# A change to a kernel

A Trainium2 kernel in Tile for eight cores. Each change is traced through the code before it is run; then its result is given, and at the end why.

## The inputs

From the reference program:

~~~python
kernel_name = 'mk_recurrent_d1_jaxref_r8_d59457'
~~~

The reference program's inputs, by name, type and shape, before any split over the cores:

~~~text
L0_attn_x: bfloat16 [4, 1024, 256]
L0_attn_l_q1: bfloat16 [8]
L0_attn_l_k1: bfloat16 [8]
L0_attn_l_q2: bfloat16 [8]
L0_attn_l_k2: bfloat16 [8]
L0_attn_wq: bfloat16 [512, 256]
L0_attn_wk: bfloat16 [512, 256]
L0_attn_wv: bfloat16 [256, 256]
L0_attn_wo: bfloat16 [256, 256]
L0_ffn_router_weight: bfloat16 [8, 256]
L0_ffn_router_bias: bfloat16 [8]
L0_ffn_gate_up_proj: bfloat16 [8, 256, 512]
L0_ffn_gate_up_proj_bias: bfloat16 [8, 512]
L0_ffn_down_proj: bfloat16 [8, 256, 256]
L0_ffn_down_proj_bias: bfloat16 [8, 256]
~~~

## The kernel

This version passes the check below. Lines that stand in the diff are not repeated here, as marked.

~~~python
import math
from contextlib import ExitStack
import ml_dtypes
import numpy as np
import concourse.bass as bass
import concourse.tile as tile
from concourse import mybir
from concourse.kernels.custom_comms.mesh import tile_mesh_allgather_device
BF = mybir.dt.bfloat16
F16 = mybir.dt.float16
F32 = mybir.dt.float32
I32 = mybir.dt.int32
ALU = mybir.AluOpType
AF = mybir.ActivationFunctionType
AX = mybir.AxisListType
L_INIT = 0.8 - 0.6 * math.exp(-0.3)
SCALE = 1.0 / math.sqrt(32.0)
T7 = math.tanh(0.851 * 7.0)
RSQRT_MAGIC = 0x5F3759DF
Y_LO, Y_HI = 1e-29, 1e32
def input_shard_spec():
    return {"L0_attn_x": (("core_a", "core_b"), None, None)}
def _consts():
    ident = np.eye(128, dtype=np.float32)
    tris, nats, natf = [], [], []
    for par in (0, 1):
        kg = np.arange(128)
        qg = 2 * np.arange(64) + par
        vis = kg[:, None] <= qg[None, :]
        tris.append(np.concatenate([vis, vis], 1).astype(np.float32))
        nats.append(np.concatenate([np.where(vis.T, 0.0, -1e30)] * 2, 0).astype(np.float32))
        vf = np.arange(256)[None, :] <= (2 * np.arange(128) + par)[:, None]
        natf.append(np.where(vf, 0.0, -1e30).astype(np.float32))
    return ident, np.stack(tris), np.stack(nats), np.stack(natf)
def _rsqrt(nc, pool, y, v, shape, tag, iters):
    a = pool.tile(shape, F32, name=f"{tag}_a", tag=f"{tag}_a")
    nc.vector.tensor_scalar(y.bitcast(I32), v.bitcast(I32), -0.5, float(RSQRT_MAGIC), ALU.mult, ALU.add)
    for _ in range(iters):
        nc.vector.scalar_tensor_tensor(a[:], y, -0.5, y, ALU.mult, ALU.mult)
        nc.vector.tensor_tensor(a[:], a[:], v, ALU.mult)
        nc.vector.scalar_tensor_tensor(y, a[:], 1.5, y, ALU.add, ALU.mult)
def kernel(tc, ins, outs):
    nc = tc.nc
    V, A, G, PE, SP = nc.vector, nc.scalar, nc.gpsimd, nc.tensor, nc.sync
    ident_np, tri_np, nat_np, natf_np = _consts()
    bf = ml_dtypes.bfloat16
    c_ident = nc.inline_tensor(ident_np.astype(bf), name="c_ident")
    c_tri = nc.inline_tensor(tri_np.astype(bf), name="c_tri")
    c_nat = nc.inline_tensor(nat_np.astype(bf), name="c_nat")
    c_natf = nc.inline_tensor(natf_np.astype(bf), name="c_natf")
    x_in = ins["L0_attn_x"]
    out = outs[0]
    with ExitStack() as es:
        cp = es.enter_context(tc.tile_pool(name="cp", bufs=1))
        wk = es.enter_context(tc.tile_pool(name="wk", bufs=2))
        ps_sc = es.enter_context(tc.tile_pool(name="ps_sc", bufs=2, space=bass.MemoryType.PSUM))
        ps_1 = es.enter_context(tc.tile_pool(name="ps_1", bufs=1, space=bass.MemoryType.PSUM))
        dp = es.enter_context(tc.tile_pool(name="dp", bufs=1, space=bass.MemoryType.DRAM))
        def sc_tile():
            return ps_sc.tile([128, 2, 512], F32, name="sc", tag="sc")
        junk = cp.tile([128, 512], BF, name="junk")
        V.memset(junk[:], 0.0)
        jk = cp.tile([128, 1], F32, name="jk")
        V.memset(jk[:], 1.0)
        eps = cp.tile([128, 1], F32, name="eps")
        V.memset(eps[:], 1e-5)
        A.activation(jk[:], jk[:], AF.Sqrt)
        def warm(n):
# ... lines 69 to 75 stand in the diff
            SP.dma_start(xs[:, 2 * i:2 * i + 2], xv[:, 2 * i:2 * i + 2])
        ident = cp.tile([128, 128], BF, name="ident")
        A.dma_start(ident[:], c_ident[:, :])
        wq_n = cp.tile([128, 4, 256], BF, name="wq_n")
        wk_n = cp.tile([128, 4, 256], BF, name="wk_n")
        wv_n = cp.tile([128, 2, 256], BF, name="wv_n")
        wo_n = cp.tile([128, 2, 256], BF, name="wo_n")
        A.dma_start(wq_n[:], ins["L0_attn_wq"].rearrange("(t p) d -> p t d", p=128))
        A.dma_start(wk_n[:], ins["L0_attn_wk"].rearrange("(t p) d -> p t d", p=128))
        A.dma_start(wv_n[:], ins["L0_attn_wv"].rearrange("(t p) d -> p t d", p=128))
        par = SP.partition_id() & 1
        parv = V.partition_id() & 1
        nat = cp.tile([128, 128], BF, name="nat")
        tri = cp.tile([128, 128], BF, name="tri")
        SP.dma_start(nat[:], c_nat[bass.ds(par, 1)].rearrange("o p c -> (o p) c"))
        SP.dma_start(tri[:], c_tri[bass.ds(par, 1)].rearrange("o p c -> (o p) c"))
        rw_n = cp.tile([8, 256], BF, name="rw_n")
        SP.dma_start(rw_n[:], ins["L0_ffn_router_weight"][:, :])
        rb = cp.tile([8, 1], BF, name="rb")
        SP.dma_start(rb[:], ins["L0_ffn_router_bias"][:].unsqueeze(1))
        gu_in, dn_in = ins["L0_ffn_gate_up_proj"], ins["L0_ffn_down_proj"]
        gw = cp.tile([128, 8, 2, 512], BF, name="gw", tag="big")
        gb = cp.tile([128, 8, 512], BF, name="gb")
        dw = cp.tile([128, 8, 2, 256], BF, name="dw")
        gwm = cp.tile([128, 8, 2, 512], F16, name="gwm")
        gub = cp.tile([8, 512], BF, name="gub")
        gu16 = cp.tile([8, 512], F16, name="gu16")
        SP.dma_start(gub[:], ins["L0_ffn_gate_up_proj_bias"][:, :])
        gud = dp.tile([8, 512], F16, name="gud")
        G.tensor_copy(gu16[:, 0:512:2], gub[:, 0:512:2])
        G.tensor_scalar(gu16[:, 1:512:2], gub[:, 1:512:2], 1.0, None, ALU.add)
        SP.dma_start(gud[:], gu16[:])
        for e0 in (0, 2, 4, 6):
            es_ = slice(e0, e0 + 2)
            SP.dma_start(gb[:, es_], gu_in[e0:e0 + 2, 127, :].unsqueeze(0).to_broadcast([128, 2, 512]))
            SP.dma_start(gw[:, es_], gu_in[e0:e0 + 2].rearrange("e (h p) c -> p e h c", p=128))
            if e0 == 0:
                SP.dma_start(gwm[127:128, :, 0, :], gud[:].unsqueeze(0))
            SP.dma_start(dw[:, es_], dn_in[e0:e0 + 2].rearrange("e (h p) c -> p e h c", p=128))
            if e0 == 0:
                dnb = cp.tile([8, 256], BF, name="dnb")
                SP.dma_start(dnb[:], ins["L0_ffn_down_proj_bias"][:, :])
                lv = cp.tile([128, 4, 8], BF, name="lv")
                for i, n in enumerate(["L0_attn_l_q1", "L0_attn_l_k1", "L0_attn_l_q2", "L0_attn_l_k2"]):
                    SP.dma_start(lv[:, i], ins[n][:].partition_broadcast(128))
            if e0 == 2:
                SP.dma_start(wo_n[:], ins["L0_attn_wo"].rearrange("(t p) d -> p t d", p=128))
        xo = cp.tile([128, 4, 256], BF, name="xo")
        SP.dma_start(xo[:], x_in[0].rearrange("(m p two) d -> two p m d", m=4, two=2)[bass.ds(par, 1)].rearrange("o p m d -> (o p) m d"))
        natf = cp.tile([128, 256], BF, name="natf")
        SP.dma_start(natf[:], c_natf[bass.ds(par, 1)].rearrange("o p c -> (o p) c"))
        id16 = cp.tile([128, 128], F16, name="id16")
        G.tensor_copy(id16[:], ident[:])
        P0 = cp.tile([128, 16, 256], BF, name="P0")
        vv = cp.tile([128, 8, 8, 33], F16, name="vv")
        G.memset(vv[:, :, :, 32:33], 1.0)
        onesc = cp.tile([128, 128], F32, name="onesc")
        G.memset(onesc[:], -1.6 * SCALE / (128.0 * 8.0))
# ... lines 134 to 151 stand in the diff
        ve = cp.tile([128, 8], F32, name="ve")
        xn = cp.tile([128, 8, 256], F16, name="xn")
        xnT = cp.tile([128, 2, 8, 128], F16, name="xnT")
        xoT = cp.tile([128, 2, 512], F16, name="xoT")
        xoM = cp.tile([128, 2, 512], F16, name="xoM")
# ... lines 157 to 230 stand in the diff
            pb = psb[:].bitcast(BF).rearrange("p a b -> p (a b)").rearrange("p (g c q) -> p g c q", g=16, c=2)
            for r in range(4):
                for u in range(2):
                    PE.transpose(pb[:, 2 * r + u].rearrange("p c q -> p (c q)"), pn[:, r, u, :], ident[:])
            for c in range(2):
                V.tensor_copy(P0[:, :, 128:192].rearrange("p (u c r) q -> p c r u q", u=2, c=2)[:, c], pb[:, 0:8, c, :].rearrange("p (r u) q -> p r u q", u=2))
        def moe_weights(e, eng):
            for h, n in ((0, 127), (1, 128)):
                eng.tensor_tensor(gwm[0:n, e, h], gw[0:n, e, h], gb[0:n, e], ALU.subtract)
        gate = cp.tile([128, 4, 256], F16, name="gate")
        W = cp.tile([128, 8, 512], F16, name="W")
        wT = cp.tile([8, 512], F16, name="wT")
        dnb2 = cp.tile([8, 256], BF, name="dnb2")
        rwT = cp.tile([128, 2, 8], F16, name="rwT")
        wd = dp.tile([8, 512], F16, name="wd")
        def router_weights():
            rwm = cp.tile([8, 256], F16, name="rwm")
            rwf = cp.tile([8, 1], F32, name="rwf")
            G.tensor_copy(rwf[:], rw_n[:, 127:128])
            G.tensor_scalar(rwm[:], rw_n[:], rwf[:], None, ALU.subtract)
            G.tensor_copy(rwm[:, 127:128], rb[:])
            psr = ps_1.tile([128, 512], F32, name="psU", tag="psU")
            prv = psr[:].bitcast(F16)
            for h in range(2):
# ... lines 255 to 292 stand in the diff
            for dst, off in ((G_, 0), (U_, 1)):
                for m in range(2):
                    cols = bass.ds(256 * m + off, 128, 2)
                    for h in range(2):
                        PE.matmul(dst[:, m, :], gwm[:, e, h, cols], xoM[:, h, 256 * c:256 * c + 256], start=h == 0, stop=h == 1)
            th = wk.tile([128, 2, 256], F16, name="th")
            A.activation(th[:], G_[:], AF.Tanh, scale=0.851)
            V.tensor_scalar(th[:], th[:], T7, 1.0, ALU.min, ALU.add)
            gl = wk.tile([128, 2, 256], F16, name="gl")
            V.scalar_tensor_tensor(gl[:], G_[:], 7.0, th[:], ALU.min, ALU.mult)
            uc = wk.tile([128, 2, 256], F16, name="uc")
            V.tensor_scalar(uc[:], U_[:], 8.0, -6.0, ALU.min, ALU.max)
            uw = wk.tile([128, 2, 256], F16, name="uw")
# ... lines 306 to 314 stand in the diff
            th = wk.tile([128, 2, 256], F32, name="sth")
# ... lines 316 to 328 stand in the diff
            Pr[m] = [cp.tile([128, 2, 256 * (m + 1)], BF, name=f"P{m}_{i}") for i in range(NR)]
            for tl in Pr[m]:
                G.memset(tl[:, :, 0:64], 0.0)
        cnt = {1: 0, 2: 0, 3: 0}
        def pair_scores(m, pr):
            t, r0 = pr // 2, 2 * (pr % 2)
            if m == 0:
                P = P0[:, 2 * pr:2 * pr + 2, :]
            else:
                P = Pr[m][cnt[m] % NR]
                cnt[m] += 1
                P = P[:]
            order = [2 * m + 1, 2 * m] + list(range(2 * m))
            nb = (len(order) + 3) // 4
            for b in range(nb):
                blk = order[4 * b:4 * b + 4]
                ps = sc_tile()
                for i, j in enumerate(blk):
                    for r2 in range(2):
                        r = r0 + r2
                        lo = 64 if (j == 2 * m + 1 or m == 0) else 0
                        PE.matmul(ps[:, r2, 128 * i + lo:128 * i + 128], kT[32 * r:32 * r + 32, t, 128 * j:128 * j + 128],
                                  qT[32 * r:32 * r + 32, t, 128 * m + lo:128 * m + 128], start=True, stop=True, tile_position=(32 * r, 0))
                if m == 0:
                    A.activation(P.rearrange("p r (b x) -> p r b x", b=2)[:, :, :, 64:128], ps[:, :, 0:256].rearrange("p r (b x) -> p r b x", b=2)[:, :, :, 64:128], AF.Exp, bias=cb[:], scale=SCALE)
                    V.tensor_tensor(P[:, :, 64:128], P[:, :, 64:128], tri[:, 0:64].unsqueeze(1).to_broadcast([128, 2, 64]), ALU.mult)
                else:
                    lo = 64 if b == 0 else 0
                    n = 128 * len(blk)
                    A.activation(P[:, :, 512 * b + lo:512 * b + n], ps[:, :, lo:n], AF.Exp, bias=cb[:], scale=SCALE)
                    if b == 0:
                        V.tensor_tensor(P[:, :, 64:192], P[:, :, 64:192], tri[:].unsqueeze(1).to_broadcast([128, 2, 128]), ALU.mult)
            return P, order
        def pair_av(av, P, order, pr):
            for r2 in range(2):
                hv = (2 * pr + r2) % 8
                for i, j in enumerate(order):
                    PE.matmul(av[:, hv, :], P[:, r2, 128 * i:128 * i + 128], vv[:, j, hv, :], start=i == 0, stop=i == len(order) - 1)
# ... lines 367 to 373 stand in the diff
            le = cp.tile([128, 2], F32, name="le")
            V.tensor_tensor(lp[:], lv[:, 0:4:2], lv[:, 1:4:2], ALU.mult)
# ... lines 376 to 388 stand in the diff
                o2 = wk.tile([128, 8, 32], F32, name="o2")
                V.tensor_tensor(o2[:], av[:, :, 0:32], rs[:].unsqueeze(2).to_broadcast([128, 8, 32]), ALU.mult)
                V.tensor_tensor(om[:], om[:], o2[:], ALU.add)
            return om
        def attn_out(m, om):
            sq = wk.tile([128, 64, 4], F32, name="sq")
            omf = om[:].rearrange("p h d -> p (h d)")
            G.tensor_tensor(sq[:].rearrange("p g k -> p (g k)"), omf, omf, ALU.mult)
            ms = wk.tile([128, 64], F32, name="ms")
            V.tensor_reduce(ms[:], sq[:], AX.X, ALU.add)
            V.tensor_scalar(ms[:], ms[:], 0.25, 1e-6, ALU.mult, ALU.add)
            rr = wk.tile([128, 64], F32, name="rr")
            _rsqrt(nc, wk, rr[:], ms[:], [128, 64], "rms", 2)
            on = wk.tile([128, 64, 4], F16, name="on")
            V.tensor_tensor(on[:], omf.rearrange("p (g k) -> p g k", k=4), rr[:].unsqueeze(2).to_broadcast([128, 64, 4]), ALU.mult)
            pst = ps_1.tile([128, 8, 33], F32, name="psA", tag="psA")
            ptv = pst[:].rearrange("p a b -> p (a b)").bitcast(F16)
            onf = on[:].rearrange("p g k -> p (g k)")
            for h in range(2):
                PE.transpose(ptv[:, 128 * h:128 * h + 128], onf[:, 128 * h:128 * h + 128], id16[:])
            oT = wk.tile([128, 2, 128], F16, name="oT")
            V.tensor_copy(oT[:].rearrange("p a b -> p (a b)"), ptv[:, 0:256])
# ... lines 411 to 429 stand in the diff
            for half in range(2):
                av = ps_1.tile([128, 8, 33], F32, name="psA", tag="psA")
                for hv in range(8):
                    g = 8 * half + hv
                    t, r = g // 4, g % 4
                    ps = sc_tile()
                    pf = ps[:].rearrange("p a b -> p (a b)")
                    for j in range(nb):
                        PE.matmul(pf[:, 128 * j:128 * j + 128], qT[32 * r:32 * r + 32, t, 128 * m:128 * m + 128],
                                  kT[32 * r:32 * r + 32, t, 128 * j:128 * j + 128], start=True, stop=True, tile_position=(32 * r, 0))
                    fs = sm[:].rearrange("p a b c -> p (a b c)")
                    if m:
                        V.tensor_copy(fs[:, 0:256 * m], pf[:, 0:256 * m])
                    V.tensor_tensor(fs[:, 256 * m:256 * m + 256], pf[:, 256 * m:256 * m + 256], natf[:], ALU.add)
                    fm = wk.tile([128, 1], F32, name="fm")
                    V.tensor_reduce(fm[:], fs[:, 0:128 * nb], AX.X, ALU.max)
                    V.tensor_scalar(fs[:, 0:128 * nb], fs[:, 0:128 * nb], fm[:], None, ALU.subtract)
                    fp = pn[:].rearrange("p a b c -> p (a b c)")
                    A.activation(fp[:, 0:128 * nb], fs[:, 0:128 * nb], AF.Exp, scale=SCALE)
                    pst = sc_tile()
                    ptb = pst[:].bitcast(BF).rearrange("p a b -> p (a b)")
                    for j in range(nb):
                        PE.transpose(ptb[:, 128 * j:128 * j + 128], fp[:, 128 * j:128 * j + 128], ident[:])
                    ft = Pr[3][0][:, 0, :]
# ... lines 454 to 460 stand in the diff
        ov = out.rearrange("b (m p two) d -> m p b two d", m=4, two=2)
        def finish(ms):
            ms_ = slice(ms[0], ms[-1] + 1)
            for m in ms:
                tmp = wk.tile([128, 256], F16, name="tmp")
                V.tensor_tensor(tmp[:], satt[:, m], gate[:, m], ALU.mult)
                V.tensor_tensor(send[:, m, :], tmp[:], xo[:, m, :], ALU.add)
            with tc.collective(replica_groups=[list(range(8))], shared_outs=[every[:, m] for m in ms], sems=len(ms)) as cc:
                for i, m in enumerate(ms):
                    cc.remote_dma_broadcast_einops(every[:, m], send[:, m], remote_sem=cc.sems[i], repeat="R p f -> S p R f")
                for i, m in enumerate(ms):
                    cc.wait_inc(cc.sems[i], 16, acquire=[every[:, m]])
            for m in ms:
                SP.dma_start(ov[m], every[:, m].rearrange("p (b two) d -> p b two d", two=2))
        def guard(ms):
            n = len(ms)
            ok = wk.tile([128, 16 * n], F32, name="ok")
            okn = wk.tile([128, 1], F32, name="okn")
            flag = wk.tile([1, 1], I32, name="flag")
            Yf = Y[:, ms[0]:ms[-1] + 1].rearrange("p m u h -> p (m u h)")
            V.tensor_scalar(ok[:], Yf, Y_LO, None, ALU.is_ge)
            V.scalar_tensor_tensor(ok[:], Yf, Y_HI, ok[:], ALU.is_le, ALU.mult)
            V.tensor_reduce(okn[:], ok[:], AX.X, ALU.add)
            psf = ps_1.tile([128, 8, 33], F32, name="psA", tag="psA")
            PE.matmul(psf[0:1, 0, 0:1], okn[:], ones[:, 0:1], start=True, stop=True)
            V.tensor_copy(flag[:], psf[0:1, 0, 0:1])
            cnt_ok = nc.values_load(flag[0:1, 0:1], min_val=0, max_val=2048 * n)
            with tc.If(cnt_ok < 2048 * n, preferred_fallthrough_block=False):
                for m in ms:
                    attn_tile_exact(m)
        moe = moe_gen()
        state = {"w": 0.0, "r": 0}
        def advance(w, per, off, top):
            state["w"] += w
# ... lines 495 to 528 stand in the diff
        finish((2, 3))
~~~

## The check

Each version is built for the chip and then run in the instruction-level simulator with its race detector on. The run must end, and the outputs must be finite and agree with the reference within bounds. A version can fail by a data race, a semaphore race, a deadlock, NaN or inf, wrong values, a read of memory that it has not written, or a refusal by the build. The simulator fills memory that was never written with NaN and refuses most reads of bytes that still belong to an earlier tile. Tile gives a tile its slot at its first write; tiles of one tag take their slots in the order in which the code first writes them, while other ready work may be reordered; a deadlock over slots is found when the kernel is built.

## Change 1, to the kernel above

~~~diff
--- before.py
+++ after.py
@@ -69,7 +69,6 @@
             ps = ps_1.tile([128, 512], F32, name="psA", tag="psA")
             for _ in range(n):
                 PE.matmul(ps[:], junk[:, 0:128], junk[:], start=True, stop=True)
-        warm(8)
         xv = x_in[0].rearrange("(j p) d -> p j d", p=128)
         xs = cp.tile([128, 8, 256], BF, name="xs")
         for i in range(4):
@@ -134,18 +133,16 @@
         ones = cp.tile([128, 128], F32, name="ones")
         G.memset(ones[:], 1.0)
         G.memset(P0[:, :, 0:64], 0.0)
-        def transpose_weight(src, nt, name, scale=None):
-            dst = cp.tile([128, 2, nt * 128], F16 if scale else BF, name=name)
-            for h in range(2):
-                ps = sc_tile()
-                pv = ps[:].bitcast(BF).rearrange("p a b -> p (a b)")
-                for t in range(nt):
-                    PE.transpose(pv[:, t * 128:(t + 1) * 128], src[:, t, h * 128:(h + 1) * 128], ident[:])
-                A.activation(dst[:, h, :], pv[:, 0:nt * 128], AF.Copy, scale=scale or 1.0)
-            return dst
-        wqT = transpose_weight(wq_n, 4, "wqT")
-        wkT = transpose_weight(wk_n, 4, "wkT")
-        wvT = transpose_weight(wv_n, 2, "wvT")
+        def weight_to_psum(src, nt, h):
+            ps = sc_tile()
+            pv = ps[:].bitcast(BF).rearrange("p a b -> p (a b)")
+            for t in range(nt):
+                PE.transpose(pv[:, t * 128:(t + 1) * 128], src[:, t, h * 128:(h + 1) * 128], ident[:])
+            return pv
+        wqT = cp.tile([128, 2, 512], BF, name="wqT")
+        wkT = cp.tile([128, 2, 512], BF, name="wkT")
+        wvT = cp.tile([128, 2, 256], BF, name="wvT")
+        woT = cp.tile([128, 2, 256], F16, name="woT")
         st = cp.tile([128, 8, 6], F32, name="st")
         mv = cp.tile([128, 8, 2], F32, name="mv")
         rstd = cp.tile([128, 8], F32, name="rstd")
@@ -157,74 +154,126 @@
         G.memset(xoM[96:128, 0, :], 1.0)
         kT = cp.tile([128, 4, 1024], F16, name="kT")
         qT = cp.tile([128, 4, 512], F16, name="qT")
-        def ln_half(half):
-            js = range(4 * half, 4 * half + 4)
-            sl = slice(4 * half, 4 * half + 4)
-            hs = slice(512 * half, 512 * half + 512)
-            os_ = slice(256 * half, 256 * half + 256)
+        def stats(*js):
             for j in js:
                 V.bn_stats(st[:, j], xs[:, j])
+        def aggr(*js):
             for j in js:
                 V.bn_aggr(mv[:, j], st[:, j])
+        def std(half):
+            sl = slice(4 * half, 4 * half + 4)
             A.activation(ve[:, sl], mv[:, sl, 1], AF.Sqrt, bias=eps[:])
-            V.reciprocal(rstd[:, sl], ve[:, sl])
+        def normalize(*js):
             for j in js:
                 V.tensor_scalar(xn[:, j], xs[:, j], mv[:, j, 0:1], rstd[:, j:j + 1], ALU.subtract, ALU.mult)
-            ps = sc_tile()
+        def xn_to_psum(half, ps):
             pv = ps[:].bitcast(F16).rearrange("p a b -> p (a b)").rearrange("p (h c) -> p h c", h=2)
-            for h in range(2):
-                for jj, j in enumerate(js):
-                    PE.transpose(pv[:, h, jj * 128:(jj + 1) * 128], xn[:, j, h * 128:(h + 1) * 128], id16[:])
-                V.tensor_copy(xoT[:, h, os_], pv[:, h, bass.ds(parv, 256, 2)])
-                A.copy(xnT[:, h, sl, :], pv[:, h, 0:512].rearrange("p (j c) -> p j c", j=4))
-        def proj_half(half):
-            hs = slice(512 * half, 512 * half + 512)
-            os_ = slice(256 * half, 256 * half + 256)
-            psq = [ps_1.tile([128, 2, 256], F32, name=n, tag=n) for n in ("psG", "psU")]
-            for t in (0, 2, 1, 3):
+            for jj in range(4):
                 for h in range(2):
-                    PE.matmul(psq[t % 2][:, t // 2, :], wqT[:, h, t * 128:(t + 1) * 128], xoT[:, h, os_], start=h == 0, stop=h == 1)
+                    PE.transpose(pv[:, h, jj * 128:(jj + 1) * 128], xn[:, 4 * half + jj, h * 128:(h + 1) * 128], id16[:])
+            return pv
+        def one_bank(n):
+            return ps_1.tile([128, 2, 256], F32, name=n, tag=n)
+        mx = cp.tile([128, 4, 2], F32, name="mx")
+        mxs = cp.tile([128, 1], F32, name="mxs")
+        sm = cp.tile([128, 4, 2, 128], F32, name="sm")
+        pn = cp.tile([128, 4, 2, 128], BF, name="pn")
+        cb = cp.tile([128, 1], F32, name="cb")
+        ET = mybir.EngineType
+        with tc.manual_schedule(engines={ET.PE, ET.Activation, ET.DVE}):
+            warm(8)
+            stats(0, 1, 2, 3)
+            aggr(0, 1, 2, 3)
+            std(0)
+            pwq = [weight_to_psum(wq_n, 4, h) for h in range(2)]
+            for h in range(2):
+                A.copy(wqT[:, h, :], pwq[h][:, 0:512])
+            stats(4)
+            V.reciprocal(rstd[:, 0:4], ve[:, 0:4])
+            normalize(0, 1, 2, 3)
+            warm(2)
+            pwk = [weight_to_psum(wk_n, 4, h) for h in range(2)]
+            for h in range(2):
+                A.copy(wkT[:, h, :], pwk[h][:, 0:512])
+            stats(5, 6)
+            pv = xn_to_psum(0, one_bank("psY"))
+            pwv = [weight_to_psum(wv_n, 2, h) for h in range(2)]
+            for h in range(2):
+                V.tensor_copy(xoT[:, h, 0:256], pv[:, h, bass.ds(parv, 256, 2)])
+                A.copy(xnT[:, h, 0:4, :], pv[:, h, 0:512].rearrange("p (j c) -> p j c", j=4))
+            stats(7)
+            aggr(4, 5, 6, 7)
+            std(1)
+            for h in range(2):
+                A.copy(wvT[:, h, :], pwv[h][:, 0:256])
+            A.activation(jk[:], jk[:], AF.Exp)
+            psq = [one_bank(n) for n in ("psG", "psU")]
+            for i in range(2):
+                for t in (i, i + 2):
+                    for h in range(2):
+                        PE.matmul(psq[i][:, t // 2, :], wqT[:, h, t * 128:(t + 1) * 128], xoT[:, h, 0:256], start=h == 0, stop=h == 1)
+            V.reciprocal(rstd[:, 4:8], ve[:, 4:8])
+            normalize(4, 5)
+            psk = []
             for i in range(2):
                 ps = sc_tile()
+                psk.append(ps)
                 for t2 in range(2):
                     t = i + 2 * t2
                     for h in range(2):
-                        PE.matmul(ps[:, t2, :], wkT[:, h, t * 128:(t + 1) * 128], xnT[:, h, 4 * half:4 * half + 4, :], start=h == 0, stop=h == 1)
-                V.tensor_copy(qT[:, i::2, os_], psq[i][:])
-                A.copy(kT[:, i::2, hs], ps[:])
-        def proj_v(half):
-            ps = sc_tile()
+                        PE.matmul(ps[:, t2, :], wkT[:, h, t * 128:(t + 1) * 128], xnT[:, h, 0:4, :], start=h == 0, stop=h == 1)
+                V.tensor_copy(qT[:, i::2, 0:256], psq[i][:])
+            A.copy(kT[:, 0::2, 0:512], psk[0][:])
+            V.tensor_copy(kT[:, 1::2, 0:128], psk[1][:, :, 0:128])
+            A.copy(kT[:, 1::2, 128:512], psk[1][:, :, 128:512])
+            pse = []
+            for r in range(4):
+                n = ("psA", "psY", "psG", "psU")[r]
+                ps = one_bank(n)
+                pse.append(ps)
+                PE.matmul(ps[:, 0], ident[:], nat[:].unsqueeze(1).to_broadcast([128, 2, 128]), start=True, stop=False)
+            for u in range(2):
+                for c in range(2):
+                    t = 2 * u + c
+                    for r in range(4):
+                        PE.matmul(pse[r][64 * c:64 * c + 64, 0, 128 * u:128 * u + 128], qT[32 * r:32 * r + 32, t, 0:64], kT[32 * r:32 * r + 32, t, 0:128], start=False, stop=u == 1, tile_position=(32 * r, 64 * c))
+            psv = sc_tile()
             for jj in range(4):
                 for h in range(2):
-                    PE.matmul(ps[:, jj // 2, 256 * (jj % 2):256 * (jj % 2) + 256], xnT[:, h, 4 * half + jj, :], wvT[:, h, :], start=h == 0, stop=h == 1)
-            A.copy(vv[:, 4 * half:4 * half + 4, :, 0:32], ps[:].rearrange("p b (u h d) -> p (b u) h d", u=2, h=8))
-        warm(12)
-        ln_half(0)
-        proj_half(0)
-        mx = cp.tile([128, 4, 2], F32, name="mx")
-        sm = cp.tile([128, 4, 2, 128], F32, name="sm")
-        pn = cp.tile([128, 4, 2, 128], BF, name="pn")
-        cb = cp.tile([128, 1], F32, name="cb")
-        pse = []
-        for r in range(4):
-            n = ("psG", "psU", "psA", "psY")[r]
-            ps = ps_1.tile([128, 2, 128], F32, name=n, tag=n)
-            pse.append(ps)
-            PE.matmul(ps[:], ident[:], nat[:].unsqueeze(1).to_broadcast([128, 2, 128]), start=True, stop=False)
-        for u in range(2):
-            for c in range(2):
-                t = 2 * u + c
-                for r in range(4):
-                    PE.matmul(pse[r][64 * c:64 * c + 64, u, :], qT[32 * r:32 * r + 32, t, 0:64], kT[32 * r:32 * r + 32, t, 0:128], start=False, stop=u == 1, tile_position=(32 * r, 64 * c))
-        for r in range(4):
-            V.tensor_reduce(mx[:, r], pse[r][:], AX.X, ALU.max)
-        mxs = cp.tile([128, 1], F32, name="mxs")
-        V.tensor_reduce(mxs[:], mx[:], AX.XY, ALU.add)
-        for r in range(4):
-            V.tensor_tensor(sm[:, r], pse[r][:], mx[:, r].unsqueeze(2).to_broadcast([128, 2, 128]), ALU.subtract)
-        psc = ps_1.tile([128, 512], F32, name="psG", tag="psG")
-        PE.matmul(psc[:, 0:1], onesc[:], mxs[:], start=True, stop=True)
-        V.tensor_copy(cb[:], psc[:, 0:1])
+                    PE.matmul(psv[:, jj // 2, 256 * (jj % 2):256 * (jj % 2) + 256], xnT[:, h, jj, :], wvT[:, h, :], start=h == 0, stop=h == 1)
+            A.copy(vv[:, 0:4, :, 0:32], psv[:].rearrange("p b (u h d) -> p (b u) h d", u=2, h=8))
+            for r in range(4):
+                V.tensor_reduce(mx[:, r], pse[r][:, 0].rearrange("p (u k) -> p u k", u=2), AX.X, ALU.max)
+            V.tensor_reduce(mxs[:], mx[:], AX.XY, ALU.add)
+            V.tensor_tensor(sm[:, 0], pse[0][:, 0].rearrange("p (u k) -> p u k", u=2), mx[:, 0].unsqueeze(2).to_broadcast([128, 2, 128]), ALU.subtract)
+        def cb_and_rest():
+            PE.matmul(pse[0][:, 1, 0:1], onesc[:], mxs[:], start=True, stop=True)
+            V.tensor_copy(cb[:], pse[0][:, 1, 0:1])
+            for r in range(1, 4):
+                V.tensor_tensor(sm[:, r], pse[r][:, 0].rearrange("p (u k) -> p u k", u=2), mx[:, r].unsqueeze(2).to_broadcast([128, 2, 128]), ALU.subtract)
+        def half1_x():
+            normalize(6, 7)
+            pv = xn_to_psum(1, one_bank("psY"))
+            for h in range(2):
+                V.tensor_copy(xoT[:, h, 256:512], pv[:, h, bass.ds(parv, 256, 2)])
+                A.copy(xnT[:, h, 4:8, :], pv[:, h, 0:512].rearrange("p (j c) -> p j c", j=4))
+        def half1_k(t):
+            ps = ps_1.tile([128, 512], F32, name="psG", tag=("psG", "psU")[t % 2])
+            for h in range(2):
+                PE.matmul(ps[:], wkT[:, h, t * 128:(t + 1) * 128], xnT[:, h, 4:8, :], start=h == 0, stop=h == 1)
+            A.copy(kT[:, t, 512:1024], ps[:])
+        def half1_q(i):
+            ps = one_bank("psY")
+            for t in (i, i + 2):
+                for h in range(2):
+                    PE.matmul(ps[:, t // 2, :], wqT[:, h, t * 128:(t + 1) * 128], xoT[:, h, 256:512], start=h == 0, stop=h == 1)
+            V.tensor_copy(qT[:, i::2, 256:512], ps[:])
+        def half1_v(i):
+            ps = one_bank("psY")
+            for jj in range(2):
+                for h in range(2):
+                    PE.matmul(ps[:, jj, :], xnT[:, h, 4 + 2 * i + jj, :], wvT[:, h, :], start=h == 0, stop=h == 1)
+            A.copy(vv[:, 4 + 2 * i:6 + 2 * i, :, 0:32], ps[:].rearrange("p u (h d) -> p u h d", h=8))
         def first_rows():
             A.activation(pn[:], sm[:], AF.Exp, scale=SCALE)
             psb = sc_tile()
@@ -255,38 +304,40 @@
                 PE.transpose(prv[:, 8 * h:8 * h + 8], rwm[:, h * 128:(h + 1) * 128], id16[0:8, 0:8])
             V.tensor_copy(rwT[:], prv[:, 0:16].rearrange("p (h e) -> p h e", h=2))
             V.tensor_scalar(dnb2[:], dnb[:], 2.0, None, ALU.mult)
-        def router(half):
-            os_ = slice(256 * half, 256 * half + 256)
-            G.tensor_copy(xoM[0:127, 0, os_], xoT[0:127, 0, os_])
-            G.tensor_copy(xoM[:, 1, os_], xoT[:, 1, os_])
+        def router():
+            for half in range(2):
+                os_ = slice(256 * half, 256 * half + 256)
+                G.tensor_copy(xoM[0:127, 0, os_], xoT[0:127, 0, os_])
+                G.tensor_copy(xoM[:, 1, os_], xoT[:, 1, os_])
             psr = ps_1.tile([128, 512], F32, name="psU", tag="psU")
-            for m in range(2):
+            for m in range(4):
                 for h in range(2):
-                    PE.matmul(psr[:, 8 * m:8 * m + 8], xoM[:, h, 256 * half + 128 * m:256 * half + 128 * m + 128], rwT[:, h, :], start=h == 0, stop=h == 1)
-            lg = wk.tile([128, 2, 8], F32, name="lg")
-            V.tensor_copy(lg[:], psr[:, 0:16].rearrange("p (m e) -> p m e", m=2))
-            t8 = wk.tile([128, 2, 8], F32, name="t8")
-            for m in range(2):
+                    PE.matmul(psr[:, 8 * m:8 * m + 8], xoM[:, h, 128 * m:128 * m + 128], rwT[:, h, :], start=h == 0, stop=h == 1)
+            lg = cp.tile([128, 4, 8], F32, name="lg")
+            V.tensor_copy(lg[:], psr[:, 0:32].rearrange("p (m e) -> p m e", m=4))
+            t8 = cp.tile([128, 4, 8], F32, name="t8")
+            for m in range(4):
                 V.max(t8[:, m], lg[:, m])
-            wgt = wk.tile([128, 2, 8], F32, name="wgt")
-            msk = wk.tile([128, 2, 8], F32, name="msk")
-            V.tensor_tensor(wgt[:], lg[:], t8[:, :, 0:1].to_broadcast([128, 2, 8]), ALU.subtract)
-            V.tensor_tensor(msk[:], lg[:], t8[:, :, 1:2].to_broadcast([128, 2, 8]), ALU.is_ge)
+            wgt = cp.tile([128, 4, 8], F32, name="wgt")
+            msk = cp.tile([128, 4, 8], F32, name="msk")
+            V.tensor_tensor(wgt[:], lg[:], t8[:, :, 0:1].to_broadcast([128, 4, 8]), ALU.subtract)
+            V.tensor_tensor(msk[:], lg[:], t8[:, :, 1:2].to_broadcast([128, 4, 8]), ALU.is_ge)
             A.activation(wgt[:], wgt[:], AF.Exp)
             V.tensor_tensor(wgt[:], wgt[:], msk[:], ALU.mult)
-            wsum = wk.tile([128, 2], F32, name="wsum")
+            wsum = cp.tile([128, 4], F32, name="wsum")
             V.tensor_reduce(wsum[:], wgt[:], AX.X, ALU.add)
             V.tensor_scalar(wsum[:], wsum[:], 2.0, None, ALU.mult)
             V.reciprocal(wsum[:], wsum[:])
-            wg16 = wk.tile([128, 2, 8], F16, name="wg16")
-            V.tensor_tensor(wg16[:], wgt[:], wsum[:].unsqueeze(2).to_broadcast([128, 2, 8]), ALU.mult)
+            wg16 = cp.tile([128, 4, 8], F16, name="wg16")
+            V.tensor_tensor(wg16[:], wgt[:], wsum[:].unsqueeze(2).to_broadcast([128, 4, 8]), ALU.mult)
             psr = ps_1.tile([128, 512], F32, name="psU", tag="psU")
             prv = psr[:].bitcast(F16)
-            for m in range(2):
+            for m in range(4):
                 PE.transpose(prv[0:8, m * 128:(m + 1) * 128], wg16[:, m], id16[:])
-            V.tensor_copy(wT[:, os_], prv[0:8, 0:256])
-            SP.dma_start(wd[:, os_], wT[:, os_])
-            SP.dma_start(W[:, :, os_], wd[:, os_].unsqueeze(0).to_broadcast([128, 8, 256]))
+            V.tensor_copy(wT[:], prv[0:8, 0:512])
+            SP.dma_start(wd[:], wT[:])
+            SP.dma_start(W[:, :, 0:256], wd[:, 0:256].unsqueeze(0).to_broadcast([128, 8, 256]))
+            SP.dma_start(W[:, :, 256:512], wd[:, 256:512].unsqueeze(0).to_broadcast([128, 8, 256]))
         def moe_round(c, e, psy):
             G_ = ps_1.tile([128, 2, 256], F32, name="psG", tag="psG")
             U_ = ps_1.tile([128, 2, 256], F32, name="psU", tag="psU")
@@ -306,9 +357,10 @@
             G.tensor_tensor(uw[:], uc[:], W[:, e, 256 * c:256 * c + 256].unsqueeze(1).to_broadcast([128, 2, 256]), ALU.mult)
             ac = wk.tile([128, 2, 256], F16, name="ac")
             V.tensor_tensor(ac[:], uw[:], gl[:], ALU.mult)
+            yield
             for tt in range(2):
                 for m in range(2):
-                    PE.matmul(psy[:, tt, :], ac[:, m, 128 * tt:128 * tt + 128], dw[:, e, m, :], start=(e == 0 and m == 0 and tt == 0), stop=False)
+                    PE.matmul(psy[c][:, tt, :], ac[:, m, 128 * tt:128 * tt + 128], dw[:, e, m, :], start=(e == 0 and m == 0 and tt == 0), stop=False)
         def moe_end(c, psy):
             for tt in range(2):
                 PE.matmul(psy[:, tt, :], wT[:, 256 * c + 128 * tt:256 * c + 128 * tt + 128], dnb2[:], start=False, stop=tt == 1)
@@ -316,13 +368,28 @@
             A.activation(th[:], psy[:], AF.Tanh, scale=0.5)
             V.scalar_tensor_tensor(gate[:, 2 * c:2 * c + 2], th[:], 1.0, psy[:], ALU.add, ALU.mult)
         def moe_gen():
+            back = None
+            psy = {}
             for c in (0, 1):
-                psy = ps_1.tile([128, 2, 256], F32, name="psY", tag="psY")
                 for e in range(8):
-                    moe_round(c, e, psy)
-                    if e == 7:
-                        moe_end(c, psy)
+                    if e == 0:
+                        psy[c] = None
+                    fr = moe_round(c, e, psy)
+                    next(fr)
+                    if back:
+                        moe_back(back, psy)
+                    back = (c, e, fr)
+                    if (c, e) == (1, 7):
+                        moe_back(back, psy)
                     yield
+        def moe_back(back, psy):
+            c, e, fr = back
+            if e == 0:
+                psy[c] = ps_1.tile([128, 2, 256], F32, name="psY", tag="psY")
+            for _ in fr:
+                pass
+            if e == 7:
+                moe_end(c, psy[c])
         NR = 4
         Pr = {}
         for m in (1, 2, 3):
@@ -367,7 +434,6 @@
         satt = cp.tile([128, 4, 256], F16, name="satt")
         Y = cp.tile([128, 4, 2, 8], F32, name="Y")
         nlam = cp.tile([128, 1], F32, name="nlam")
-        late = {}
         def lam():
             lp = cp.tile([128, 2, 8], F32, name="lp")
             ls = cp.tile([128, 2], F32, name="ls")
@@ -376,13 +442,18 @@
             V.tensor_reduce(ls[:], lp[:], AX.X, ALU.add)
             A.activation(le[:], ls[:], AF.Exp)
             V.tensor_scalar(nlam[:], le[:, 1:2], le[:, 0:1], -L_INIT, ALU.subtract, ALU.add)
-            late["woT"] = transpose_weight(wo_n, 2, "woT", scale=0.5 * (1.0 - L_INIT))
-        def half_out(m, half, av, om):
+            for h in range(2):
+                ps = one_bank("psY")
+                pv = ps[:].bitcast(BF).rearrange("p a b -> p (a b)")
+                for t in range(2):
+                    PE.transpose(pv[:, t * 128:(t + 1) * 128], wo_n[:, t, h * 128:(h + 1) * 128], ident[:])
+                A.activation(woT[:, h, :], pv[:, 0:256], AF.Copy, scale=0.5 * (1.0 - L_INIT))
+        def half_out(m, half, av, om, pool=None):
             V.tensor_copy(Y[:, m, half], av[:, :, 32])
             rs = wk.tile([128, 8], F32, name="rs")
             V.reciprocal(rs[:], Y[:, m, half])
             if half == 0:
-                om = wk.tile([128, 8, 32], F32, name="om")
+                om = (pool or wk).tile([128, 8, 32], F32, name="om")
                 V.tensor_tensor(om[:], av[:, :, 0:32], rs[:].unsqueeze(2).to_broadcast([128, 8, 32]), ALU.mult)
             else:
                 V.tensor_scalar(rs[:], rs[:], nlam[:], None, ALU.mult)
@@ -411,19 +482,28 @@
             pss = ps_1.tile([128, 8, 33], F32, name="psA", tag="psA")
             psv = pss[:].rearrange("p a b -> p (a b)")[:, 0:256]
             for h in range(2):
-                PE.matmul(psv, oT[:, h, :], late["woT"][:, h, :], start=h == 0, stop=h == 1)
+                PE.matmul(psv, oT[:, h, :], woT[:, h, :], start=h == 0, stop=h == 1)
             V.tensor_copy(satt[:, m, :], psv)
-        def attn_tile(m):
-            om = None
-            for half in range(2):
-                av = ps_1.tile([128, 8, 33], F32, name="psA", tag="psA")
-                for pp in range(4):
-                    pr = 4 * half + pp
+        def attn_gen():
+            back = []
+            av = om = None
+            units = [(m, pr) for m in (1, 0, 2, 3) for pr in range(8)]
+            for n in range(len(units) + 1):
+                if n < len(units):
+                    m, pr = units[n]
                     P, order = pair_scores(m, pr)
+                    back.append((m, pr, P, order))
+                if n:
+                    m, pr, P, order = back.pop(0)
+                    if pr % 4 == 0:
+                        av = ps_1.tile([128, 8, 33], F32, name="psA", tag="psA")
                     pair_av(av, P, order, pr)
-                    yield
-                om = half_out(m, half, av, om)
-            attn_out(m, om)
+                    if pr % 4 == 3:
+                        om = half_out(m, pr // 4, av, om)
+                    if pr == 7:
+                        attn_out(m, om)
+                if n < len(units):
+                    yield units[n]
         def attn_tile_exact(m):
             om = None
             nb = 2 * m + 2
@@ -454,7 +534,7 @@
                     V.tensor_copy(ft[:, 0:128 * nb], ptb[:, 0:128 * nb])
                     for j in range(nb):
                         PE.matmul(av[:, hv, :], ft[:, 128 * j:128 * j + 128], vv[:, j, hv, :], start=j == 0, stop=j == nb - 1)
-                om = half_out(m, half, av, om)
+                om = half_out(m, half, av, om, cp)
             attn_out(m, om)
         send = cp.tile([128, 4, 256], BF, name="send")
         every = cp.tile([128, 4, 8, 256], BF, name="every", tag="big")
@@ -495,34 +575,25 @@
             while state["r"] < top and state["w"] >= state["r"] * per + off:
                 next(moe)
                 state["r"] += 1
-        proj_v(0)
-        router_weights()
-        router(0)
-        first_rows()
+        sched = {
+            (1, 1): [half1_x],
+            (1, 2): [router_weights, router],
+            (1, 3): [lambda: [half1_k(t) for t in range(4)]],
+            (1, 4): [lambda: [half1_q(i) for i in range(2)]],
+            (1, 5): [lambda: [half1_v(i) for i in range(2)], first_rows],
+            (1, 6): [lam],
+            (2, 4): [lambda: guard((0, 1)), lambda: finish((0, 1))],
+        }
         for e in range(8):
             moe_weights(e, G)
-        ln_half(1)
-        for m in (1, 0):
-            for i, _ in enumerate(attn_tile(m)):
-                if m == 1 and i == 1:
-                    proj_half(1)
-                if m == 1 and i == 2:
-                    proj_v(1)
-                if m == 1 and i == 3:
-                    lam()
-                if m == 1 and i == 5:
-                    router(1)
-                advance(2 * m + 3, 7.5, 10, 8)
-        while state["r"] < 8:
-            next(moe)
-            state["r"] += 1
-        guard((0, 1))
-        state["w"] = 0
-        for m in (2, 3):
-            for i, _ in enumerate(attn_tile(m)):
-                advance(2 * m + 3, 14.0, 14.0 * -8 + 8, 14)
-                if m == 2 and i == 0:
-                    finish((0, 1))
+        cb_and_rest()
+        for m, pr in attn_gen():
+            for f in sched.get((m, pr), ()):
+                f()
+            if m == 1 and pr >= 4 or m == 0:
+                advance(1.0, 1.4, 0, 8)
+            elif m >= 2:
+                advance(1.0, 2.0, -4, 14)
         guard((2, 3))
         for _ in moe:
             pass
~~~

### Trace

1. Hunks in order.
- `warm(8)` moves to later in the code (tag psA).
- `transpose_weight` becomes `weight_to_psum`, which returns the PSUM view. wqT, wkT, wvT and woT are now allocated up front.
- LN, projections and first-row scores are rewritten inside `tc.manual_schedule` (tags sc, psA, psY, psG, psU). Half 1 becomes `half1_x/k/q/v`.
- `router()` handles four m at once, with its tiles in cp.
- `moe_round` yields before its down matmuls. `moe_gen`/`moe_back` delay them by one round, and psY is taken in `moe_back`.
- `lam` fills woT through psY. `half_out` gains a pool argument.
- `attn_gen` runs AV one pair behind the scores. The exact path takes `om` from cp.
- The driver becomes a `sched` table. `w` is no longer reset.

2. PSUM space: sc takes 2 slots × 2 banks = 4, and psA, psY, psG, psU take one each, so 8. `one_bank` is 2×256×4 = 2048 bytes, one bank. The cp growth is five small router tiles plus a 1 KiB `om`, with no large new tile.

3. Does the fixed order inside the manual block wait on something later?
- sc order: pwq0, pwq1, pwk0, pwk1, pwv0, pwv1, psk0, psk1, psv. pwk0 needs `A.copy(wqT...)`, written before it. pwv needs the wkT copies, also before it. psk0 needs `A.copy(wvT[:, h, :]...)`, before it. psv needs `A.copy(kT[:, 0::2, 0:512], psk[0][:])`, before it.
- psA: warm(8), warm(2), pse[0]. The warm tiles have no readers.
- psY: the xn transposes, read by V and A before pse[1] takes the bank.
- psG/psU: psq, read by `V.tensor_copy(qT[:, i::2, 0:256], psq[i][:])` before pse[2] and pse[3].

Every release precedes the next claim, so code order is itself a feasible order.

4. Shapes in that block. `xn_to_psum` bitcasts [128,2,256] F32 to 1024 F16, so h=2 and c=512. The index `bass.ds(parv, 256, 2)` reaches at most 1+510 = 511. Both h now share a bank, read by V and A; Tile serializes two engines on one bank of a tile. pse[r][:, 0] is 256 columns against a moving [128,2,128], 256 elements. psk[1] is split 0:128 to V and 128:512 to A; together they cover kT's odd t.

5. Accumulation bits. The Trainium skill's PSUM page says a start clears bits over the whole bank, not data.
- psq[i]: region t//2=0 completes both h before region 1 starts. half1_q and half1_v do likewise.
- pse: one start, by the identity matmul over columns 0:256. The score matmuls then add with start=False, r going to separate banks, so different row tiles r do not share one.
- The cb matmul starts in pse[0] column 256 once `mx[:, 0]` and `sm[:, 0]` have been read. It clears bits only, and that group has ended.

6. Statistics: `std(0)` follows aggr(0..3). stats(4), stats(5, 6) and stats(7) precede aggr(4..7), then std(1), reciprocal, normalize(4, 5), and normalize(6, 7) in `half1_x`. All eight xn blocks are written before the transposes read them.

7. Is each operand of attention written in time?
- (1,0) uses order [3,2,0,1], so kT columns 0..511, qT 128..255, and cb from `cb_and_rest()`, called before the loop.
- AV of m=1 reads vv 0..3, from psv.
- (2,0) needs kT up to 767, qT 256..383, vv 4 and 5: these come at (1,3), (1,4), (1,5).
- P0 columns 128:192 come from first_rows at (1,5); the first m=0 AV runs after score (0,1).
- `router` at (1,2) reads xoT's second half, written at (1,1).

8. MoE counts. At (1,4) w=1, and r goes 0→1. At (1,5) w=2≥1.4: front e=1, then `moe_back` for e=0 claims psY. After (0,7), w=12≥9.8, so r=8: fronts 0..7, backs 0..6. At (2,0) w=13≥8·2−4=12: the ninth `next` runs back (0,7) and `moe_end(0)`. `finish((0,1))` at (2,4) reads gate 0:2, already written. satt[0] is written when (0,7) pops, before the yield of (2,0). At the end, (1,7) runs back (1,6), then itself, so gate 2:4 precedes `finish((2, 3))`.

9. `lam` at (1,6) takes `one_bank("psY")` after psy[0] took the same single slot at (1,5), and psy[0] is freed only by `moe_end(0)` in code at (2,0). Does that close a cycle? woT waits, so attn_out(1)'s `PE.matmul(psv, oT[:, h, :], woT...)` waits, its psA tile waits, and av of m=0 waits behind it. psy[0]'s release needs fronts 0..7 and backs 0..7: gwm, xoM, W, dw, wT, dnb2, psG/psU, and wk tags th, gl, uc, uw, ac, sth. None of these needs psA, satt, woT, om or sc. nlam comes from V and A work that needs no psY. So MoE half 0 can finish alone while attention stalls; ready work may be reordered, and manual_schedule has ended by then. The stall costs time and closes no cycle. psy[1] queues after lam's two tiles, which then run.

10. Other psY users: half1_x, half1_q, half1_v at (1,1), (1,4), (1,5) all precede psy[0]. psU: router_weights, two router tiles, half1_k t=1 and 3, then fronts; each release is written earlier.

11. The If at (2,4): score (2,4) is done and AV (2,3) with half_out(2,0) is done, so psA is free but the wk `om` of m=2 is live. The exact path takes `om` from cp, one slot, freed by each attn_out before the next m. sc scores are consumed by Exp. psY holds psy[1], which the exact path does not touch. The branch overwrites Pr[3][0] columns 0:64, which m=3 would later take as zeros; it is entered only if a row sum leaves Y_LO..Y_HI. cb still comes from the summed maxima of the same rows, so nothing changed drives Y out of range.

12. `every` shares tag big with gw, whose readers are the `moe_weights` calls before the loop; the finish at (2,4) comes later. `late` is gone and both former uses now name woT.

13. Weighing: no fault follows. The riskiest access is lam's psY tile behind psy[0]; it closes on `if e == 7: moe_end(c, psy[c])`, reached at (2,0) with no input from lam. If that judgement fails, a slot deadlock at build is the likely outcome. The forecast is a pass.

Verdict before the run: it passes the check (chance of passing: 75 in 100).

### Result

The version passed the check.

## Why change 1 passed

A near version deadlocked:

~~~text
concourse.bass_interp.DeadlockException: Deadlock detected!
Tile om_1423 (needed by I-1306, BassTileConditionalBlock from kernel.py::568) is waiting for a slot of tag 'om' (without tag= or offset=, a tile's tag is its name) of pool 'wk' (bufs=2); only 1 of that tag's slots is held (by om_1281), but this control-flow block can't start until as many are free as its body uses.
If the tiles on a line above must be live at the same time, raise bufs= for their tag or give some of them another tag.
Core 0, ins I-1946, InstTensorTensor from kernel.py::546 deadlocked waiting for instruction I-1569, InstTensorCopy from kernel.py::486 to complete in instruction I-1946
[cut]
~~~

From that version to this one:

~~~diff
--- before.py
+++ after.py
@@ -449,10 +449,10 @@
                     PE.transpose(pv[:, t * 128:(t + 1) * 128], wo_n[:, t, h * 128:(h + 1) * 128], ident[:])
                 A.activation(woT[:, h, :], pv[:, 0:256], AF.Copy, scale=0.5 * (1.0 - L_INIT))
-        def half_out(m, half, av, om):
+        def half_out(m, half, av, om, pool=None):
             V.tensor_copy(Y[:, m, half], av[:, :, 32])
             rs = wk.tile([128, 8], F32, name="rs")
             V.reciprocal(rs[:], Y[:, m, half])
             if half == 0:
-                om = wk.tile([128, 8, 32], F32, name="om")
+                om = (pool or wk).tile([128, 8, 32], F32, name="om")
                 V.tensor_tensor(om[:], av[:, :, 0:32], rs[:].unsqueeze(2).to_broadcast([128, 8, 32]), ALU.mult)
             else:
@@ -535,5 +535,5 @@
                     for j in range(nb):
                         PE.matmul(av[:, hv, :], ft[:, 128 * j:128 * j + 128], vv[:, j, hv, :], start=j == 0, stop=j == nb - 1)
-                om = half_out(m, half, av, om)
+                om = half_out(m, half, av, om, cp)
             attn_out(m, om)
         send = cp.tile([128, 4, 256], BF, name="send")
@@ -577,5 +577,4 @@
                 state["r"] += 1
         sched = {
-            (1, 0): [cb_and_rest],
             (1, 1): [half1_x],
             (1, 2): [router_weights, router],
@@ -588,4 +587,5 @@
         for e in range(8):
             moe_weights(e, G)
+        cb_and_rest()
         for m, pr in attn_gen():
             for f in sched.get((m, pr), ()):
~~~

The tightest place is the `tc.If` inside `guard((0, 1))`, now issued at `(2, 4)`. The iteration that scores (2,4) then pops (2,3) before it yields, and `pr % 4 == 3` runs `half_out(2, 0)`. The `om` of m=2 is therefore live across the If, because its readers, the second `half_out` and `attn_out(2, om)`, come later in the code.

The deciding rule comes from the message: a control-flow block "can't start until as many are free as its body uses". In the near version the body took `om` from `wk` (bufs=2), and its two tiles, for m=0 and m=1, use both slots. One was held by om_1281, likely the `om` of m=2, so om_1423 waited. The last release of that slot lies behind the block, which closes the cycle; I-1946, at line 546, is the `tmp` multiply in `finish`, behind the block; it waits for I-1569, at line 486, the copy into `satt` in `attn_out`, likely the one inside the block.

`om = half_out(m, half, av, om, cp)` with `(pool or wk).tile` gives the body its own `om` slot in `cp`. One slot suffices, since each exact `attn_out` ends its use before the next m. At `guard((2, 3))` the generator has finished, so no normal `om` is live.

The other difference, `cb_and_rest()` moved before the loop, has no part in this message. In the near version it ran after the scores of (1,0), whose Exp reads `cb`, so that read stood in the code before the write of `cb`.

The kernel before the change took the exact `om` from `wk` too, but ran `guard((0, 1))` before `attn_tile(2)` began.

On a chip. No chip run of this version is shown, and a pass in the simulator leaves that open.

The trace in hindsight. The forecast was right. Step 11 decided it: it found "the wk `om` of m=2 is live" at the If and closed it on the `cp` slot. It did not state the whole-block slot rule that the message gives. Step 2 is false: "five small router tiles" should be six (lg, t8, wgt, msk, wsum, wg16); no space total depended on it.

Step 13 ranked lam's psY tile as the riskiest access; the near run broke at `om` instead. The pass settles step 9's doubt for the build: no slot cycle between lam's tiles and psy[0]. No step rested on left-out lines; step 9's free reordering is the stated scheduling rule.

To carry over. When a change moves a `tc.If` into the middle of a software-pipelined loop, list the tiles live across it and, for each tag in which the body takes new tiles, check that as many slots are left free as those tiles use.
